# A change to a kernel

A Trainium2 kernel in raw Bass. Each change is traced through the code before it is run; then its result is given, and at the end why.

## The inputs

From the reference program:

~~~python
kernel_name = 'mk_gnn_preln_d1_gnn_r8_e1dc40'
_drawn_inputs = setup_inputs
def setup_inputs(seed: int=0):
    np.random.seed(seed)
    _w = jnp.asarray
    def _rec_inputs():
        import jax
        import jax.numpy as jnp
        _gk = jax.random.key(seed)
        x = -0.000202 + 1 * jax.random.normal(jax.random.fold_in(_gk, 1), (12500, 128), jnp.float32)
        src = jax.random.randint(jax.random.fold_in(_gk, 2), (200000,), 0, 12500, jnp.int32)
        dst = jax.random.randint(jax.random.fold_in(_gk, 3), (200000,), 0, 12500, jnp.int32)
        _o = jnp.argsort(dst, stable=True)
        src = src[_o]
        dst = dst[_o]
        edge_attr_128 = -8.16379e-05 + 0.999858 * jax.random.normal(jax.random.fold_in(_gk, 12), (200000, 128), jnp.float32)
        edge_weight = jax.random.uniform(jax.random.fold_in(_gk, 13), (200000,), jnp.float32, 0.0, 0.999998)
        return (x, src, dst, edge_attr_128, edge_weight)
    x, src, dst, edge_attr_128, edge_weight = _rec_inputs()
    def _L0_gnn_setup():
        import jax, jax.numpy as jnp
        import numpy as np
        N_NODES = 6250
        N_EDGES = 100000
        D = 128
        EPS = 1e-12
        key = jax.random.key(seed)
        ks = jax.random.split(key, 12)
        s = 1.0 / np.sqrt(D)
        return {'node_features': jax.random.normal(ks[0], (N_NODES, D), jnp.float32), 'edge_features': jax.random.normal(ks[1], (N_EDGES, D), jnp.float32), 'src': jax.random.randint(ks[2], (N_EDGES,), 0, N_NODES, jnp.int32), 'dst': jax.random.randint(ks[3], (N_EDGES,), 0, N_NODES, jnp.int32), 'edge_weight_raw': jax.random.uniform(ks[4], (N_EDGES,), jnp.float32), 'W_pool': jax.random.normal(ks[5], (D, D), jnp.float32) * s, 'b_pool': jnp.zeros((D,), jnp.float32), 'W1_self': jax.random.normal(ks[6], (D, D), jnp.float32) * s, 'W1_neigh': jax.random.normal(ks[7], (D, D), jnp.float32) * s, 'b1': jnp.zeros((D,), jnp.float32), 'W2_self': jax.random.normal(ks[8], (D, D), jnp.float32) * s, 'W2_neigh': jax.random.normal(ks[9], (D, D), jnp.float32) * s, 'b2': jnp.zeros((D,), jnp.float32)}
    _L0_gnn_all = _L0_gnn_setup()
    _L0_gnn_in = {k: v for k, v in _L0_gnn_all.items() if k in ('W_pool', 'b_pool', 'W1_self', 'W1_neigh', 'b1', 'W2_self', 'W2_neigh', 'b2')}
    del _L0_gnn_all
    return {'x': x, 'src': src, 'dst': dst, 'edge_attr_128': edge_attr_128, 'edge_weight': edge_weight, 'L0_gnn_W_pool': _L0_gnn_in['W_pool'], 'L0_gnn_b_pool': _L0_gnn_in['b_pool'], 'L0_gnn_W1_self': _L0_gnn_in['W1_self'], 'L0_gnn_W1_neigh': _L0_gnn_in['W1_neigh'], 'L0_gnn_b1': _L0_gnn_in['b1'], 'L0_gnn_W2_self': _L0_gnn_in['W2_self'], 'L0_gnn_W2_neigh': _L0_gnn_in['W2_neigh'], 'L0_gnn_b2': _L0_gnn_in['b2']}
def setup_inputs(seed=0):
    import zlib
    import numpy as np
    out = dict(_drawn_inputs(seed))
    spreads = {'L0_gnn_b_pool': (0.0, 0.8), 'L0_gnn_b1': (0.0, 0.8), 'L0_gnn_b2': (0.0, 0.1)}
    factors = {'edge_weight': 8.0, 'L0_gnn_W_pool': 8.0, 'L0_gnn_W1_neigh': 8.0, 'L0_gnn_W2_neigh': 8.0}
    for name, (base, spread) in spreads.items():
        noise = np.random.default_rng([zlib.crc32(name.encode()), seed]).standard_normal(out[name].shape)
        drawn = base * np.exp(spread * noise) if base else spread * noise
        out[name] = jnp.asarray(drawn.astype(out[name].dtype))
    for name, factor in factors.items():
        out[name] = (out[name] * factor).astype(out[name].dtype)
    return out
~~~

## The kernel

This version passes the check below. Parts that the changes do not touch are left out, as marked.

~~~python
from contextlib import ExitStack
import concourse.bass as bass
from concourse import mybir
P = 128
D = 128
N = 12500
E = 200000
NT = 98
NP = NT * P
TS = 1563
EP = TS * P
T = 16
NB = (TS + T - 1) // T
GT = 4
NGR = (NT + GT - 1) // GT
NG = 16
NX = 16
NS = 3
RW = D + 1
NRS = 3
# ... lines 21 to 31 stand in the diff
K1 = len(Q1) * NJ
# ... lines 33 to 40 stand in the diff
PICKS = {(phase, t + j * n // NJ): [] for phase, t, n in QUADS for j in range(NJ)}
# ... lines 42 to 77 stand in the diff
    return XAT[t] if t in XAT else K + AT[t]
# ... lines 79 to 84 left out
I32 = mybir.dt.int32
TWO = 0x40000000
U8 = mybir.dt.uint8
def tiles_of(g):
    if g >= NGR:
        return range(NGR * GT + (g - NGR) * GT, NGR * GT + (g - NGR + 1) * GT)
    return range(g * GT, min(g * GT + GT, NT))
# ... lines 92 to 102 stand in the diff
    return (OWN_FIRST + OWN_EACH * (g + 1)) // T + 1
def build(nc, x, src, srcq, srcr, dstx, ew, w_pool, b_pool, w1s, w1n, b1, w2s, w2n, b2, out):
    feat = nc.dram_tensor("feat_tab", (NP, D), F32).ap()
# ... lines 106 to 111 stand in the diff
        def sb(name, shape, dt=F32):
            return ctx.enter_context(nc.sbuf_tensor(name, shape, dt))
        def ps(name, shape, dt=F32):
            return ctx.enter_context(nc.psum_tensor(name, shape, dt))
        def sem(name):
            return ctx.enter_context(nc.semaphore(name))
        A = sb("A", [P, NT, D])
        AB = A[:, :, :].rearrange("p n d -> p (n d)").bitcast(BF16).rearrange("p (n k d) -> p n k d", k=2, d=D)
# ... lines 120 to 123 left out
        S = sb("S", [P, NS, T, RW])
        S2 = S[:, :, :, :].rearrange("p n t d -> p n (t d)")[:, :, 0:T * D].rearrange("p n (t d) -> p n t d", d=D)
        SR = (S, S2)
        TMP = S[:, NS - 1, :, :].rearrange("p t d -> p (t d)")[:, 0:TS]
# ... lines 128 to 143 stand in the diff
        WS = sb("WS", [P, TS])
        HL = sb("HL", [P, TS + 1])
        HB = HL[:, :].bitcast(BF16)[:, 0:TS]
# ... lines 147 to 152 stand in the diff
            for k in shape:
# ... lines 154 to 158 left out
        NR = part(NRS, GT, RW)
        NTT = part(2, GT, P)
        RST = part(3, GT, D)
        X = part(3, GT, D)
# ... lines 163 to 166 left out
        nident = sb("nident", [P, P], BF16)
        kcode = sb("kcode", [P, NJ])
# ... lines 169 to 171 left out
        F = sb("F", [P, 3, GT, D])
# ... lines 173 to 180 stand in the diff
        qi = sb("qi", [P, 1], I32)
# ... lines 182 to 193 left out
        iot = scr[:, :].bitcast(I32)
# ... lines 195 to 201 left out
        deg = sb("deg", [P, NT])
# ... lines 203 to 213 left out
        ki = rn[:, :].bitcast(I32)
        pT = [ps(f"pT{i}", [P, GT, P]) for i in range(2)]
        pM = [ps(f"pM{i}", [P, GT, D]) for i in range(2)]
# ... lines 217 to 223 stand in the diff
        s_srcx = sem("s_srcx")
# ... lines 225 to 238 left out
        s_fst = [sem(f"s_fst{i}") for i in range(3)]
# ... lines 240 to 249 left out
        s_mul = sem("s_mul")
# ... lines 251 to 257 left out
        s_oh = sem("s_oh")
        s_hist = sem("s_hist")
        s_hc = sem("s_hc")
        s_cum = sem("s_cum")
        s_e = sem("s_e")
        s_rp = sem("s_rp")
        s_rc = sem("s_rc")
# ... lines 265 to 275 left out
        s_rst = sem("s_rst")
# ... lines 277 to 284 left out
        s_qc = sem("s_qc")
        s_x2 = [sem(f"s_xx{i}") for i in range(3)]
        s_y = sem("s_y")
        s_si = [sem(f"s_si{i}") for i in range(2)]
# ... lines 289 to 295 stand in the diff
        s_qs = sem("s_qs")
        s_sp = sem("s_sp")
        s_sd = sem("s_sd")
        s_ring = [sem(f"s_ring{i}") for i in range(3)]
        s_os = [sem(f"s_os{i}") for i in range(3)]
        s_ost = [sem(f"s_ost{i}") for i in range(3)]
        def rows(tab, g):
            n = len(tiles_of(g))
            return tab[g * GT * P:(g * GT + n) * P, :].rearrange("(j p) d -> p j d", p=P)
        def uses(slot, n, of):
            return len(range(slot, of, n))
# ... lines 307 to 334 stand in the diff
            return A[:, g * GT:g * GT + len(tiles_of(g)), :]
        def in_quad(bank, n):
            return bank[:, 0:n * P].rearrange("p (k n) -> p k n", k=n)
# ... lines 338 to 348 left out
        def row_offsets(eng, k, p, name):
            regs = [eng.alloc_register(f"{name}{k}_{p + r}") for r in range(RL)]
            eng.load(regs, IX[k:k + 1, p:p + RL])
            return regs
# ... lines 353 to 357 left out
        def _(sp):
# ... lines 359 to 362 left out
            for i, n in enumerate(LOADS):
# ... lines 364 to 366 left out
                if i == 1:
                    sp.dma_start(W[:, 0, :], w_pool).then_inc(s_w, 16)
                    sp.dma_start(BB[:, :], b_pool.rearrange("(a d) -> a d", a=1).to_broadcast([P, D])).then_inc(s_bb, 16)
                if i == 3:
                    sp.dma_start(SRC[:, K:TS], src[:, K:TS]).then_inc(s_src, 16)
                    sp.dma_start(CUR[:, :], dstx[1:EP + 1].rearrange("(p t) -> p t", p=P)).then_inc(s_dst, 16)
                    sp.dma_start(PRV[:, :], dstx[0:EP].rearrange("(p t) -> p t", p=P)).then_inc(s_dst, 16)
# ... lines 374 to 381 stand in the diff
                sp.wait_ge(s_feat, g + 1)
                sp.dma_start(rows(feat, g), F[:, g % 3, 0:len(tiles_of(g)), :]).then_inc(s_fst[g % 3], 16)
            sp.wait_ge(s_qe, 1)
# ... lines 385 to 393 stand in the diff
                for r in range(RL):
                    p = i * RL + r
                    fetch_row(sp, GR[p:p + 1, k % NGS, :], phase, ahead[r], s_row[k % NGS])
            def store_blocks(phase):
# ... lines 398 to 401 left out
                load_chunk(phase, 0)
# ... lines 403 to 427 stand in the diff
                        sp.wait_ge(s_wc, b + 1)
                    sp.dma_start(tab[:, r[0]:r[-1] + 1, :], SR[phase][:, b % NS, 0:len(r), 0:w])\
                        .then_inc(s_sst[b % NS], 16)
            def load_nodes(g):
                if g >= 3:
                    sp.wait_ge(s_qt, g - 2)
                sp.dma_start(RST[:, g % 3, 0:len(tiles_of(g)), :], rows(htab, g)).then_inc(s_ring[g % 3], 16)
            def store_own(g):
                sp.wait_ge(s_qc, g + 1)
                sp.dma_start(rows(owntab, g), F[:, g % 3, 0:len(tiles_of(g)), :]).then_inc(s_os[g % 3], 16)
# ... lines 438 to 469 stand in the diff
                load_own(g)
            for g in range(NGR):
                sp.wait_ge(s_y, g + 1)
                sp.dma_start(rows(out, g), F[:, g % 3, 0:len(tiles_of(g)), :]).then_inc(s_ost[g % 3], 16)
# ... lines 474 to 540 left out
        def _(act):
# ... lines 542 to 556 left out
            for i in range(NGR + 3):
# ... lines 558 to 563 left out
                if i == 13:
                    act.wait_ge(s_m, 1)
# ... lines 566 to 573 stand in the diff
                    if p % RL == 0:
                        ahead[:] = row_offsets(act, len(RAT) + k, p, "arow")
                    fetch_row(act, GA[p:p + 1, k % NGS, :], phase, ahead[p % RL], s_arow[k % NGS])
            def multiply(phase, t):
# ... lines 578 to 597 left out
                if t % 4 == 0 and (phase or t >= 8):
                    act.wait_ge(s_cmb, phase * TS + max(t - 4, 0))
                act.activation(scaled(t), v, ACT.Copy, scale=EW[:, t:t + 1]).then_inc(s_mul, 1)
                if (phase, t) in TAKEN:
# ... lines 602 to 608 stand in the diff
            all_done(act, s_fst, NGR)
            for b in range(NB):
# ... lines 611 to 615 left out
                if b >= NS:
                    arrived(act, s_sst, b - NS)
                act.activation(S[:, b % NS, 0:len(r), D], WS[:, r[0]:r[-1] + 1], ACT.Copy).then_inc(s_wc, 1)
# ... lines 619 to 626 stand in the diff
                    normalise(NGR + b - 2)
                if 0 <= b - 5 < NGX - NGR:
                    rectify(NGR + b - 5)
            for g in range(NGR):
                r = tiles_of(g)
                act.wait_ge(s_rst, g + 1)
                for j in r:
                    ins = act.activation(F[:, g % 3, j % GT, :], RST[:, g % 3, j % GT, :], ACT.Square,
# ... lines 635 to 655 left out
        def _(dve):
            chain = [0]
            def link(ins):
                chain[0] += 1
                ins.then_inc(s_v, 1)
                dve.wait_ge(s_v, chain[0])
# ... lines 662 to 717 left out
            def prelude():
# ... lines 719 to 721 left out
                link(dve.tensor_scalar(WS[:, :], TMP[:, :], TMP[:, 0:1], None, ALU.is_equal, ALU.add,
                                       accum_out=cnt[:, :]))
# ... lines 724 to 732 stand in the diff
                dve.tensor_scalar(dg[:, 1, :], ident[:, :], TMP[:, TS - 1:TS], None, ALU.mult).then_inc(s_dg, 1)
# ... lines 734 to 738 left out
                link(dve.tensor_tensor_scan(cwx[:, 1:P + 1], abc[:, :], pC[:, P:2 * P], 0.0, ALU.mult, ALU.add))
# ... lines 740 to 745 stand in the diff
                b, i = t // T, t % T
# ... lines 747 to 750 left out
                elif i == 0 and phase:
                    dve.wait_ge(s_sst[b], 16 * uses(b, NS, NB))
# ... lines 753 to 759 left out
                if phase == 0:
                    ins = dve.scalar_tensor_tensor(out=o, in0=prev, scalar=C[:, t:t + 1], in1=g,
                                                   op0=ALU.add, op1=ALU.max)
                else:
                    ins = dve.scalar_tensor_tensor(out=o, in0=prev, scalar=M[:, t:t + 1], in1=g,
                                                   op0=ALU.mult, op1=ALU.add)
                ins.then_inc(s_cmb, 1)
            def one_hots(k):
                r = steps_of(k)
# ... lines 769 to 780 stand in the diff
                dve.wait_ge(s_hc, 1)
# ... lines 782 to 787 stand in the diff
                link(dve.scalar_tensor_tensor(out=ef[:, :], in0=inc[:, :], scalar=-1.0, in1=tot[:, :],
                                              op0=ALU.add, op1=ALU.subtract))
                link(dve.tensor_tensor(inc[:, :], ef[:, :], pC[:, 256:256 + NT], ALU.add))
                dve.tensor_scalar(eidx[:, :], inc[:, :], 0.0, None, ALU.max).then_inc(s_e, 1)
            def carry(phase):
                w = (abc, cbc)[phase == 0]
                dve.wait_ge(s_lt, phase + 1)
                dve.tensor_tensor_scan(CX[:, 1:P + 1], w[:, :], pC[:, 0:P], 0.0,
                                       (ALU.mult, ALU.add)[phase == 0],
                                       (ALU.add, ALU.max)[phase == 0]).then_inc(s_cx, 1)
# ... lines 798 to 800 left out
                dve.wait_ge(s_fg, 16 * (phase + 1))
# ... lines 802 to 841 stand in the diff
                if i == 0 and b == H0:
                    dve.wait_ge(s_hl, 1)
# ... lines 844 to 851 stand in the diff
                    stats(NGR + b - 1)
# ... lines 853 to 856 left out
            for b in range(NB):
                for t in steps_of(b):
                    combine(0, t)
                    for u, j in PICKS.get((0, t), ()):
# ... lines 861 to 867 stand in the diff
                for j in r:
# ... lines 869 to 873 left out
            def copy_rows(phase, g):
                n = len(tiles_of(g))
# ... lines 876 to 886 stand in the diff
                                                   op0=ALU.mult, op1=ALU.add)
                return ins
            for i in range(NGR + 1):
                if i >= 1:
# ... lines 891 to 893 left out
                    add_scaled(0, g, RST[:, g % 3, :, :]).then_inc(s_rst, 1)
# ... lines 895 to 903 left out
            dve.wait_ge(s_b, 96)
# ... lines 905 to 911 stand in the diff
                    pick(u, j)
            carry(1)
            for i in range(NGR + 1):
                if i >= 1:
# ... lines 916 to 921 left out
                    dve.scalar_tensor_tensor(out=F[:, g % 3, 0:n, :], in0=pM[g % 2][:, 0:n, :], scalar=0.0,
                                             in1=X[:, g % 3, 0:n, :], op0=ALU.max,
                                             op1=ALU.add).then_inc(s_y, 1)
                if i < NGR:
# ... lines 926 to 936 stand in the diff
                    pe.wait_ge(s_h0, g - 1 if g < NGR else g)
                for j in tiles_of(g):
                    ins = pe.transpose(pT[bank(g)][:, j % GT, :], raw(g)[:, j % GT, :], ident[:, :])
                ins.then_inc(s_tp, 1)
            def pool_features(g):
# ... lines 942 to 944 left out
                for j in tiles_of(g):
                    ins = project(pM[bank(g)][:, j % GT, :], turned(g)[:, j % GT, :], 0)
# ... lines 947 to 954 left out
            pe.wait_ge(s_b, 96)
            def histogram(k):
# ... lines 957 to 963 stand in the diff
                pe.wait_ge(s_ac, u + 1)
# ... lines 965 to 1001 stand in the diff
                    pe.matmul(pC[:, P:2 * P], ones[:, :], dg[:, 1, :], start=True, stop=True).then_inc(s_bc, 1)
                if 0 <= b - 3 < NGX - NGR:
# ... lines 1004 to 1018 stand in the diff
                pe.transpose(pC[:, 0:P], SR[phase][:, last // T % NS, last % T, 0:D], ident[:, :]).then_inc(s_lt, 1)
                pe.wait_ge(s_cx, phase + 1)
                pe.transpose(pC[:, P:2 * P], CX[:, 0:P], ident[:, :]).then_inc(s_cp, 1)
            def node_stage(phase, read):
                for g in range(NGR):
                    k = phase * NGR + g
                    for j in tiles_of(g):
                        arrived(pe, s_n, j, phase * NT)
                        ins = pe.transpose(pT[g % 2][:, j % GT, :], NR[:, g % NRS, j % GT, 0:D], ident[:, :])
# ... lines 1028 to 1031 left out
                    for j in tiles_of(g):
                        ins = project(pM[g % 2][:, j % GT, :], NTT[:, g % 2, j % GT, :], (2, 4)[phase])
                    ins.then_inc(s_mm, 1)
            carry(0)
            node_stage(0, s_rst)
            pe.wait_ge(s_hn, NGR)
# ... lines 1038 to 1044 stand in the diff
                ins.then_inc(s_qt, 1)
            def project_own(g):
                pe.wait_ge(s_qh, g + 1)
                if g >= 1:
                    pe.wait_ge(s_qc, g)
                n = len(tiles_of(g))
# ... lines 1051 to 1067 stand in the diff
                    g = OWN[t + AHEAD]
# ... lines 1069 to 1089 left out
    srcq = np.stack([srcs[:, list(quad_steps(u))].T.reshape(-1) for u in range(QN)])
# ... lines 1091 to 1104 left out
~~~

## The check

Each version is built for the chip and then run in the instruction-level simulator with its race detector on. The run must end, and the outputs must be finite and agree with the reference within bounds. A version can fail by a data race, a semaphore race, a deadlock, NaN or inf, wrong values, a read of memory that it has not written, or a refusal by the build. The simulator fills memory that was never written with NaN and refuses most reads of bytes that still belong to an earlier tile. The race detector takes semaphore waits and drains, with what follows from them, as order. Queue order serves between TensorE's matmuls and transposes, except in the row-tile case below; on another engine it does not order a compute instruction's write after an earlier compute instruction's read, whatever the distance. It also counts as data races, when nothing orders them, two engines on one PSUM bank and 32-partition quadrant, reads included; two matmuls from different row tiles of one tiling mode into one bank and quadrant; and two Pool instructions in which different Q7 cores both read or both write the same 16 partitions, the cores being counted from each operand's start partition. A wait on an engine's compute instruction covers its earlier compute instructions. Most reads of SBUF or PSUM bytes last written under another tensor's name are refused, padding included.

## Change 1, to the kernel above

~~~diff
--- before.py
+++ after.py
@@ -21,11 +21,12 @@
 K = 88
 LOADS = [1, 1, 2, 4, 5, 6, 6]
 NGX = NGR + K // GT
-XAT = {320 + 6 * i: i for i in range(K)}
+XAT = {128 + 6 * i: i for i in range(K)}
 SEQ = [t for t in range(TS) if t not in XAT]
 NJ = NT // 2
 SPL = 76
-Q1 = [(0, T * 55 + 80 * i, 80) for i in range(8)]
+SPL1 = 160
+Q1 = [(0, 568 + 68 * i, 68) for i in range(14)]
 Q2 = [(1, SPL + 62 * i, 62) for i in range(22)]
 QUADS = Q1 + Q2
 QN = len(QUADS)
@@ -33,8 +34,9 @@
 NHOT = 4
 def quad_steps(u):
     phase, t, n = QUADS[u]
-    t = (t + n + (20, 25)[phase]) // 4 * 4
-    t += 4 * (t % 16 == 8)
+    t = (t + n + 25) // 4 * 4
+    while t % 16 == 8 or phase == 0 and any(t + i in XAT for i in range(4)):
+        t += 4
     return range(t, t + 4)
 def quad_mul(u):
     return QUADS[u][0] * TS + quad_steps(u)[-1] + 1
@@ -42,36 +44,42 @@
 for u, (phase, t, n) in enumerate(QUADS):
     for j in range(NJ):
         PICKS[phase, t + j * n // NJ].append((u, j))
-STARTS = {(phase, t // T): u for u, (phase, t, n) in enumerate(QUADS)}
-TAKEN = {(phase, t + n + (3, 7)[phase]): u for u, (phase, t, n) in enumerate(QUADS)}
-READ = {(phase, t + n + (7, 11)[phase]): u for u, (phase, t, n) in enumerate(QUADS)}
+SOURCES = {(phase, t // T - 3): u for u, (phase, t, n) in enumerate(QUADS)}
+TAKEN = {(phase, t + n + 7): u for u, (phase, t, n) in enumerate(QUADS)}
+READ = {(phase, t + n + 11): u for u, (phase, t, n) in enumerate(QUADS)}
 SPLIT = [(g, k) for r in range(0, NGR, 2) for k in range(3) for g in range(r, min(r + 2, NGR))]
 SPLIT_AT = {gk: n for n, gk in enumerate(SPLIT)}
 assert len(SPLIT) < SPL
+SPLIT_STEPS = {SPL1 + 4 * n: n for n in range(len(SPLIT))}
 PAT = {(QUADS[u][0], t): (u, i) for u in range(QN) for i, t in enumerate(quad_steps(u))}
 RL = 16
 CH = P // RL
 NGS = 2
-def chunk_block(c):
-    return 7 * c // 16
-def row_step(p):
-    return 2 * p // 3
-ROWT = [T * (chunk_block(CH * k + CH - 1) + 2) + 9 for k in range(27)]
-ROWA = [T * ((row_step(P * (m + 1)) + 8 + T - 1) // T) + 11 for m in range(17)]
-RAT = {(phase, t): phase * len(ROWT) + k for phase in range(2) for k, t in enumerate(ROWT)}
-AAT = {(phase, t): phase * len(ROWA) + m for phase in range(2) for m, t in enumerate(ROWA)}
-ROWORD = list(RAT)
-ROWORDA = list(AAT)
-NCH = CH * len(ROWT)
+STEPS = (SEQ, range(TS))
+PER = 6.9
+RATE = 1.4
+def chunk_block(phase, c):
+    return STEPS[phase][int(PER * c)] // T
+def row_block(phase, m):
+    return (STEPS[phase][int(P * (m + 1) / RATE)] + 8 + T - 1) // T
+ROWT = [(phase, T * (chunk_block(phase, CH * k + CH - 1) + 2) + 9) for phase in range(2) for k in range(26)]
+ROWA = [(phase, T * row_block(phase, m) + 11) for phase in range(2) for m in range((15, 16)[phase])]
+RAT = {pt: k for k, pt in enumerate(ROWT)}
+AAT = {pt: m for m, pt in enumerate(ROWA)}
+NRT = [len([1 for ph, t in ROWT if ph == phase]) for phase in range(2)]
+NRA = [len([1 for ph, t in ROWA if ph == phase]) for phase in range(2)]
+ROWORD = ROWT
+ROWORDA = ROWA
+ORDER = [{t: n for n, t in enumerate(steps)} for steps in STEPS]
 BYROW = {**RAT, **AAT}
 assert all(t < TS and t not in XAT and (phase, t) not in PAT for phase, t in BYROW)
 assert len(BYROW) == len(RAT) + len(AAT) <= P
 GORD = [(0, t) for t in SEQ if (0, t) not in PAT and (0, t) not in BYROW] + \
     [(1, t) for t in range(TS) if (1, t) not in PAT and (1, t) not in BYROW]
-LT = 8
 SLOT = {pt: n for n, pt in enumerate(GORD)}
 AT = {t: n for n, t in enumerate(SEQ)}
 H0 = 3
+HE = 92
 def slot_of(phase, t):
     return SLOT.get((phase, t))
 def column(t):
@@ -92,11 +100,16 @@
 def steps_of(b):
     return range(b * T, min(b * T + T, TS))
 def hist_of(b):
-    return [k for k in (2 * (b - H0), 2 * (b - H0) + 1) if 0 <= k < NB]
+    early = 2 * (30 - H0)
+    if b < 30:
+        return [k for k in (2 * (b - H0), 2 * (b - H0) + 1) if k >= 0]
+    return [k for k in range(early, NB) if 30 + (k - early) * (HE - 30) // (NB - early) == b]
 AHEAD = 16
 OWN_FIRST, OWN_EACH = 120, 57
 OWN = {OWN_FIRST + OWN_EACH * g: g for g in range(NGR + 1)}
 assert max(OWN) + AHEAD < TS and OWN_FIRST > len(SPLIT) + AHEAD
+def own_groups(b):
+    return [g for g in range(3 * b, 3 * b + 3) if 0 <= g < NGR]
 def own_load_block(g):
     return (OWN_FIRST + OWN_EACH * g - AHEAD) // T - 2
 def own_store_block(g):
@@ -106,6 +119,7 @@
     htab = nc.dram_tensor("h_tab", (NP, D), F32).ap()
     scan1 = nc.dram_tensor("scan1", (EP, RW), F32).ap()
     scan2 = nc.dram_tensor("scan2", (EP, D), F32).ap()
+    own1tab = nc.dram_tensor("own1_tab", (NP, D), F32).ap()
     owntab = nc.dram_tensor("own_tab", (NP, D), F32).ap()
     codes = nc.dram_tensor("codes", (QN, 8 * P), BF16).ap()
     with ExitStack() as ctx:
@@ -128,16 +142,10 @@
         SRC = sb("SRC", [P, TS], I32)
         nh, nl = T * NT, T * P
         CP = sb("CP", [P, nh + nl])
-        SI = CP[:, 0:8 * P].bitcast(I32).rearrange("p (k n) -> p k n", k=2)
-        SE = CP[:, 0:8 * P].bitcast(BF16).rearrange("p (k n) -> p k n", k=2)
-        OH = CP[:, 8 * P:24 * P].rearrange("p (k j n) -> p k j n", k=2, j=2)
-        HOT = CP[:, 8 * P:24 * P].bitcast(BF16).rearrange("p (k n) -> p k n", k=NHOT)
-        ROWS = CP[:, 24 * P:28 * P]
-        kc = sb("kc", [P, NT])
         CUR = CP[:, 0:TS].bitcast(I32)
         PRV = CP[:, nh:nh + TS].bitcast(I32)
-        HI = CP[:, 0:nh].bitcast(BF16).rearrange("p (k t n) -> p k t n", k=2, t=T)
-        LO = CP[:, nh:nh + nl].bitcast(BF16).rearrange("p (k t n) -> p k t n", k=2, t=T)
+        HI = CP[:, 0:nh].bitcast(BF16).rearrange("p (k n t) -> p k n t", k=4, t=8)
+        LO = CP[:, nh:nh + nl].bitcast(BF16).rearrange("p (k n t) -> p k n t", k=4, t=8)
         EW = sb("EW", [P, TS])
         M = sb("M", [P, TS])
         C = sb("C", [P, TS])
@@ -147,6 +155,11 @@
         LB = HL[:, :].bitcast(BF16)[:, TS + 1:2 * TS + 1]
         U = sb("U", [P, K * D])
         XR = U[:, :].rearrange("p (k d) -> p k d", d=D)
+        LO1 = U[:, 0:NT * P // 2].bitcast(BF16).rearrange("p (n d) -> p n d", d=D)
+        PB = (U[:, NT * P // 2:NT * P // 2 + 28 * P], CP[:, 0:28 * P])
+        SE = [v[:, 0:8 * P].rearrange("p (k n) -> p k n", k=2) for v in PB]
+        HOT = [v[:, 8 * P:24 * P].bitcast(BF16).rearrange("p (k n) -> p k n", k=NHOT) for v in PB]
+        ROWS = [v[:, 24 * P:28 * P] for v in PB]
         at = [0]
         def part(*shape):
             n = 1
@@ -173,8 +186,7 @@
         FR = sb("FR", [P, RW])
         CX = sb("CX", [P, P + 1])
         W = sb("W", [P, 5, D])
-        BR = sb("BR", [1, D])
-        BO = sb("BO", [P, D])
+        BO = [sb(f"BO{i}", [P, D]) for i in range(2)]
         ident = sb("ident", [P, P])
         upper = sb("upper", [P, P])
         ones = sb("ones", [P, P])
@@ -217,7 +229,6 @@
         pH = ps("pH", [P, 512])
         pR = [ps(f"pR{i}", [P, 512]) for i in range(2)]
         pC = ps("pC", [P, 512])
-        PH16 = pH[:, :].bitcast(BF16)
         s_w = sem("s_w")
         s_b = sem("s_b")
         s_bb = sem("s_bb")
@@ -289,7 +300,6 @@
         s_o2 = sem("s_o2")
         s_od = sem("s_od")
         s_ac = sem("s_ac")
-        s_ft = [sem(f"s_ft{i}") for i in range(K // LT + 1)]
         s_pq = sem("s_pq")
         s_qi = sem("s_qi")
         s_qe = sem("s_qe")
@@ -307,28 +317,31 @@
         def all_done(eng, sems, of, times=1):
             for i, s in enumerate(sems):
                 eng.wait_ge(s, 16 * uses(i, len(sems), of) * times)
-        def arrived(eng, sems, i, of=0):
+        def arrived(eng, sems, i, of=0, times=1):
             n = len(sems)
-            eng.wait_ge(sems[i % n], 16 * (uses(i % n, n, of) + i // n + 1))
-        iota_ps = pC[:, 384:512]
-        def table_tile(phase, j):
-            if phase:
-                return A[:, j, :]
-            return XR[:, j, :] if j < K else HL[:, (j - K) * D:(j - K + 1) * D]
+            eng.wait_ge(sems[i % n], 16 * (times * uses(i % n, n, of) + i // n + 1))
+        iota2 = pC[:, :].bitcast(BF16).rearrange("p (n t) -> p n t", t=8)
         def bank(g):
             return g % 2 if g < NGR else 0
-        def low_tile(j):
+        def low_tile(phase, j):
+            if phase == 0:
+                return LO1[:, j, :]
             return LOU[:, j, :] if j < LU else LOH[:, j - LU, :]
-        def third(g, k):
+        def third(phase, g, k):
             r = tiles_of(g)
             a, c = r[0], r[-1] + 1
             if k < 2:
                 return AB[:, a:c, k, :]
+            if phase == 0:
+                return LO1[:, a:c, :]
             return LOU[:, a:c, :] if c <= LU else LOH[:, a - LU:c - LU, :]
         def scaled(t):
             return (pT, pM)[t // 4 % 2][1][:, t % 4, :]
         def picked(u):
-            return (pM[0][:, :, :].rearrange("p a b -> p (a b)"), pC[:, :])[u % 2]
+            second = (pR[0], pC)[QUADS[u][0]]
+            return (pM[0][:, :, :].rearrange("p a b -> p (a b)"), second[:, :])[u % 2]
+        def sources(phase):
+            return (pR[1], pH)[phase][:, :]
         def raw(g):
             if g >= NGR:
                 return XR[:, (g - NGR) * GT:(g - NGR + 1) * GT, :]
@@ -374,8 +387,8 @@
                     sp.dma_start(EW[:, :], ew.rearrange("(p t) -> p t", p=P)).then_inc(s_ew, 16)
                     sp.dma_start(IX[:, :], srcr).then_inc(s_ixl, 16)
                     sp.dma_start(QX[0:QN, 4 * P:8 * P].bitcast(I32), srcq).then_inc(s_qi, 16)
-            sp.dma_start(BR[:, :], b1.rearrange("(a d) -> a d", a=1)).then_inc(s_b, 16)
-            sp.dma_start(BO[:, :], b2.rearrange("(a d) -> a d", a=1).to_broadcast([P, D])).then_inc(s_b, 16)
+            for i, b in enumerate((b1, b2)):
+                sp.dma_start(BO[i][:, :], b.rearrange("(a d) -> a d", a=1).to_broadcast([P, D])).then_inc(s_b, 16)
             for i, w in enumerate((w1s, w1n, w2s, w2n)):
                 sp.dma_start(W[:, i + 1, :], w).then_inc(s_b, 16)
             for g in range(NGR):
@@ -385,9 +398,9 @@
             sp.dma_start(codes, QB[0:QN, :]).then_inc(s_qs, 16)
             ahead = []
             def load_chunk(phase, c):
-                ahead[:] = row_offsets(sp, phase * len(ROWT) + c // CH, c % CH * RL, "row")
+                ahead[:] = row_offsets(sp, phase * NRT[0] + c // CH, c % CH * RL, "row")
             def fetch_chunk(phase, c):
-                k, i = phase * len(ROWT) + c // CH, c % CH
+                k, i = phase * NRT[0] + c // CH, c % CH
                 if i == 0 and k >= NGS:
                     ph, before = ROWORD[k - NGS]
                     sp.wait_ge(s_mul, ph * TS + before + 1)
@@ -403,25 +416,22 @@
                 all_done(sp, (s_fst, s_hst)[phase], NGR)
                 for b in range(NB):
                     r = steps_of(b)
-                    for i in range(K // LT + 1):
-                        if (phase, b) == (0, feat_block(i)):
-                            load_feat(i)
-                    if (phase, b) == (0, QUADS[0][1] // T - 2):
-                        load_sources(0)
-                        load_sources(1)
-                    v = STARTS.get((phase, b), 0) + 1
-                    if 2 <= v < QN:
-                        sp.wait_ge(s_o2, (v - 2) * NJ + 1)
-                        load_sources(v)
+                    if (phase, b) in SOURCES:
+                        load_sources(SOURCES[phase, b])
+                    if phase == 0:
+                        for g in own_groups(b - 3):
+                            load_feat(g)
+                        for g in own_groups(b - 1):
+                            store_own1(g)
                     if phase:
                         for g in range(NGR):
                             if b == own_load_block(g):
                                 load_nodes(g)
                             if b == own_store_block(g):
                                 store_own(g)
-                    for c in [c for c in range(NCH) if chunk_block(c) == b]:
+                    for c in [c for c in range(CH * NRT[phase]) if chunk_block(phase, c) == b]:
                         fetch_chunk(phase, c)
-                        if c + 1 < NCH:
+                        if c + 1 < CH * NRT[phase]:
                             load_chunk(phase, c + 1)
                     sp.wait_ge(s_cmb, phase * TS + r[-1] + 1)
                     if phase == 0:
@@ -438,32 +448,41 @@
             def load_own(g):
                 sp.dma_start(RST[:, g % 3, 0:len(tiles_of(g)), :], rows(owntab, g)).then_inc(s_ring[g % 3], 16)
             def load_sources(u):
-                if QUADS[u][0]:
-                    sp.dma_start(SE[:, u % 2, :], codes[u:u + 1, :].to_broadcast([P, 8 * P])).then_inc(s_si[u % 2], 16)
-                else:
-                    sp.dma_start(SI[:, u % 2, :], srcq[u:u + 1, :].to_broadcast([P, 4 * P])).then_inc(s_si[u % 2], 16)
-            def feat_block(i):
-                return (last_use(i) // T if i < K // LT else QUADS[0][1] // T - 3) + 1
-            def last_use(i):
-                return max(t for t, k in XAT.items() if k // LT == i)
-            def load_feat(i):
-                a, c = i * LT, (i * LT + LT if i < K // LT else NT)
-                if i == 0:
-                    all_done(sp, s_fst, NGR)
-                if i < K // LT:
-                    sp.wait_ge(s_mul, last_use(i) + 1)
-                    to = XR[:, a:c, :]
+                phase = QUADS[u][0]
+                if phase == 0:
+                    sp.wait_ge(s_mul, max(t for t, i in XAT.items() if i * D < NT * P // 2 + 8 * P) + 1)
                 else:
                     sp.wait_ge(s_hist, NB)
-                    to = HL[:, 0:(c - a) * D].rearrange("p (j d) -> p j d", d=D)
-                sp.dma_start(to, feat[a * P:c * P, :].rearrange("(j p) d -> p j d", p=P)).then_inc(s_ft[i], 16)
+                if u >= 2:
+                    sp.wait_ge(s_o2, (u - 2) * NJ + 1)
+                sp.dma_start(SE[phase][:, u % 2, :].bitcast(BF16), codes[u:u + 1, :].to_broadcast([P, 8 * P]))\
+                    .then_inc(s_si[u % 2], 16)
+            def store_own1(g):
+                sp.wait_ge(s_rc, g + 1)
+                if g >= 3:
+                    arrived(sp, s_os, g - 3)
+                sp.dma_start(rows(own1tab, g), raw(g)).then_inc(s_os[g % 3], 16)
+            def load_feat(g):
+                arrived(sp, s_os, g)
+                if g >= 3:
+                    arrived(sp, s_ring, g - 3)
+                sp.dma_start(raw(g), rows(feat, g)).then_inc(s_ring[g % 3], 16)
+            def load_own1(g):
+                if g >= 3:
+                    sp.wait_ge(s_rst, g - 2)
+                sp.dma_start(X[:, g % 3, 0:len(tiles_of(g)), :], rows(own1tab, g)).then_inc(s_ring[g % 3], 16)
             store_blocks(0)
+            sp.wait_ge(s_od, K1)
+            for g in range(3):
+                load_own1(g)
             for g in range(NGR):
                 sp.wait_ge(s_hn, g + 1)
                 sp.dma_start(rows(htab, g), A[:, g * GT:g * GT + len(tiles_of(g)), :])\
                     .then_inc(s_hst[g % 3], 16)
+                if g + 3 < NGR:
+                    load_own1(g + 3)
             store_blocks(1)
-            all_done(sp, s_os, NGR)
+            all_done(sp, s_os, NGR, 2)
             sp.wait_ge(s_qt, NGR)
             for g in range(3):
                 load_x(g)
@@ -566,8 +585,11 @@
                     act.activation(C[:, :], M[:, :], ACT.Identity, scale=-NEG, bias=neg[:, 0:1]).then_inc(s_c, 1)
             ahead = []
             def fetch_rows(phase, t):
-                for q in [q for q in range(3 * t // 2, 3 * (t + 1) // 2) if q < P * len(ROWA)]:
-                    k, p = phase * len(ROWA) + q // P, q % P
+                if t not in ORDER[phase]:
+                    return
+                n = ORDER[phase][t]
+                for q in [q for q in range(int(RATE * n), int(RATE * (n + 1))) if q < P * NRA[phase]]:
+                    k, p = phase * NRA[0] + q // P, q % P
                     if p == 0 and k >= NGS:
                         ph, before = ROWORDA[k - NGS]
                         act.wait_ge(s_mul, ph * TS + before + 1)
@@ -602,7 +624,7 @@
                     u = TAKEN[phase, t]
                     act.wait_ge(s_od, (u + 1) * NJ)
                     act.wait_ge(s_pq, u)
-                    act.activation(ROWS, picked(u), ACT.Copy).then_inc(s_ac, 1)
+                    act.activation(ROWS[phase], picked(u), ACT.Copy).then_inc(s_ac, 1)
             act.wait_ge(s_ew, 16)
             act.wait_ge(s_h0, NGR)
             act.wait_ge(s_ix, 1)
@@ -619,8 +641,6 @@
                 if b == 1:
                     act.activation(HB[:, :], PRV, ACT.Copy)
                     act.activation(LB[:, :], CUR, ACT.Copy).then_inc(s_hl, 1)
-                act.wait_ge(s_rp, b + 1)
-                act.activation(A[:, b, :], pR[b % 2][:, 0:D], ACT.Copy).then_inc(s_rc, 1)
                 if 0 <= b - 1 < NGX - NGR:
                     deviation(NGR + b - 1)
                 if 0 <= b - 2 < NGX - NGR:
@@ -724,9 +744,10 @@
                 link(dve.tensor_tensor(ac[:, :], eqf[:, :], M[:, 0:1], ALU.mult))
                 dve.tensor_tensor(q[:, :], qb[:, :], cnt[:, :], ALU.add).then_inc(s_q, 1)
                 link(dve.tensor_tensor_scan(TMP[:, :], M[:, :], EW[:, :], 0.0, ALU.mult, ALU.add))
-                dve.tensor_copy(iota_ps, iot[:, :])
+                again = S[:, 1, :, :].rearrange("p t d -> p (t d)")[:, 0:4 * P]
+                dve.tensor_copy(again.bitcast(BF16).rearrange("p (n t) -> p n t", t=8),
+                                iot[:, :].unsqueeze(2).to_broadcast([P, P, 8]))
                 dve.tensor_scalar(nident[:, :], ident[:, :], -1.0, None, ALU.mult)
-                dve.tensor_copy(kc[:, :], ki[:, :])
                 dve.tensor_scalar(kcode[:, :].bitcast(I32), ki[:, :].rearrange("p (j k) -> p j k", k=2)[:, :, 1],
                                   16, TWO, ALU.logical_shift_left, ALU.bitwise_or)
                 dve.tensor_scalar(dg[:, 0, :], ident[:, :], ac[:, 0:1], None, ALU.mult)
@@ -740,6 +761,7 @@
                 link(dve.tensor_tensor(scr[:, :], cwx[:, 0:P], ident[:, :], ALU.mult))
                 link(dve.tensor_reduce(cw1[:, :], scr[:, :], mybir.AxisListType.X, ALU.add))
                 dve.tensor_scalar(CUR[:, :], CUR[:, :], 127, None, ALU.bitwise_and)
+                link(dve.tensor_copy(pC[:, :], again))
                 dve.tensor_tensor_scan(WS[:, :], M[:, :], EW[:, :], cw1[:, 0:1], ALU.mult,
                                        ALU.add).then_inc(s_ws, 1)
             def combine(phase, t):
@@ -769,12 +791,15 @@
                 n = len(r)
                 if k >= 2:
                     dve.wait_ge(s_hist, k - 1)
-                c = slice(r[0], r[-1] + 1)
-                dve.tensor_tensor(HI[:, k % 2, 0:n, :], HB[:, c].unsqueeze(2).to_broadcast([P, n, NT]),
-                                  iota_ps[:, 0:NT].unsqueeze(1).to_broadcast([P, n, NT]), ALU.is_equal)
-                dve.tensor_tensor(LO[:, k % 2, 0:n, :], LB[:, c].unsqueeze(2).to_broadcast([P, n, P]),
-                                  iota_ps.unsqueeze(1).to_broadcast([P, n, P]),
-                                  ALU.is_equal).then_inc(s_oh, 1)
+                for h in range(0, n, 8):
+                    m = min(8, n - h)
+                    c = slice(r[0] + h, r[0] + h + m)
+                    v = 2 * (k % 2) + h // 8
+                    dve.tensor_tensor(HI[:, v, :, 0:m], HB[:, c].unsqueeze(1).to_broadcast([P, NT, m]),
+                                      iota2[:, 0:NT, 0:m], ALU.is_equal)
+                    ins = dve.tensor_tensor(LO[:, v, :, 0:m], LB[:, c].unsqueeze(1).to_broadcast([P, P, m]),
+                                            iota2[:, :, 0:m], ALU.is_equal)
+                ins.then_inc(s_oh, 1)
             def run_ends():
                 dve.wait_ge(s_hist, NB)
                 dve.tensor_copy(deg[:, :], pH[:, 0:NT]).then_inc(s_hc, 1)
@@ -782,6 +807,7 @@
                 dve.tensor_scalar(has[:, :], deg[:, :], 1.0, None, ALU.min)
                 link(dve.tensor_scalar(ef[:, :], deg[:, :], 1.0, None, ALU.max))
                 link(dve.reciprocal(rdeg[:, :], ef[:, :]))
+            def run_indices():
                 dve.wait_ge(s_cum, 1)
                 link(dve.tensor_copy(tot[:, :], pC[:, 0:NT]))
                 link(dve.tensor_tensor_scan(inc[:, :], ones[:, 0:NT], tot[:, :], 0.0, ALU.mult, ALU.add))
@@ -802,40 +828,33 @@
                 dve.tensor_tensor(FR[:, 0:D], FR[:, 0:D], scr[:, :],
                                   (ALU.add, ALU.max)[phase == 0]).then_inc(s_ff, 1)
             def pick(u, j):
-                k = u * NJ + j
-                if QUADS[u][0]:
-                    pick_split(u, j, k)
-                    return
+                phase, k = QUADS[u][0], u * NJ + j
                 if j == 0:
                     arrived(dve, s_si, u)
                     dve.wait_ge(s_o2, k)
-                    link(dve.tensor_copy(pH[:, :], SI[:, u % 2, :]))
-                if k >= 2:
-                    dve.wait_ge(s_od, k - 1)
-                dve.tensor_tensor(OH[:, k % 2, :, :], pH[:, :].unsqueeze(1).to_broadcast([P, 2, 4 * P]),
-                                  kc[:, 2 * j:2 * j + 2].unsqueeze(2).to_broadcast([P, 2, 4 * P]),
+                    link(dve.tensor_copy(sources(phase), SE[phase][:, u % 2, :]))
+                if k >= NHOT:
+                    dve.wait_ge(s_od, max(phase * K1, k - NHOT + 1))
+                dve.tensor_scalar(HOT[phase][:, k % NHOT, :], sources(phase).bitcast(BF16), kcode[:, j:j + 1], None,
                                   ALU.is_equal).then_inc(s_o2, 1)
-            def pick_split(u, j, k):
-                if j == 0:
-                    arrived(dve, s_si, u)
-                    dve.wait_ge(s_o2, k)
-                    link(dve.tensor_copy(pH[:, :], SI[:, u % 2, :].bitcast(F32)))
-                dve.wait_ge(s_od, max(K1, k - NHOT + 1))
-                dve.tensor_scalar(HOT[:, k % NHOT, :], PH16[:, :], kcode[:, j:j + 1], None,
-                                  ALU.is_equal).then_inc(s_o2, 1)
-            def split(n):
+            def split(phase, n):
                 g, k = SPLIT[n]
-                if n == 0:
+                if n == 0 and phase:
                     all_done(dve, s_hst, NGR)
-                dve.wait_ge(s_sp, n + 1)
-                dve.tensor_copy(third(g, k), in_quad(pR[g % 2], len(tiles_of(g)))).then_inc(s_sd, 1)
+                dve.wait_ge(s_sp, phase * len(SPLIT) + n + 1)
+                dve.tensor_copy(third(phase, g, k), in_quad(pR[g % 2], len(tiles_of(g)))).then_inc(s_sd, 1)
+            def add_own1(g):
+                dve.wait_ge(s_rp, g + 1)
+                n = len(tiles_of(g))
+                dve.tensor_tensor(raw(g), in_quad(pR[g % 2], n), BO[0][:, :].unsqueeze(1).to_broadcast([P, n, D]),
+                                  ALU.add).then_inc(s_rc, 1)
             def keep_own(g):
                 dve.wait_ge(s_qp, g + 1)
                 if g >= 3:
-                    arrived(dve, s_os, g - 3)
+                    arrived(dve, s_os, g - 3, NGR)
                 n = len(tiles_of(g))
                 dve.tensor_tensor(F[:, g % 3, 0:n, :], in_quad(pR[1], n),
-                                  BO[:, :].unsqueeze(1).to_broadcast([P, n, D]), ALU.add).then_inc(s_qc, 1)
+                                  BO[1][:, :].unsqueeze(1).to_broadcast([P, n, D]), ALU.add).then_inc(s_qc, 1)
             def beside(b, i):
                 if i == T - 1 and b == 0:
                     prelude()
@@ -844,8 +863,15 @@
                 for k in hist_of(b):
                     if i == (3, 11)[k % 2]:
                         one_hots(k)
-                if i == 0 and b == H0 + NB // 2 + 1:
+                if (b, i) == (HE + 1, 12):
                     run_ends()
+                if (b, i) == (HE + 2, 6):
+                    run_indices()
+                for n, g in enumerate(own_groups(b)):
+                    if i == 4 * n + 2:
+                        add_own1(g)
+                if T * b + i in SPLIT_STEPS:
+                    split(0, SPLIT_STEPS[T * b + i])
                 if i == 1 and 0 <= b - 2 < NGX - NGR:
                     scales(NGR + b - 2)
                 if i == 5 and 0 <= b - 1 < NGX - NGR:
@@ -861,7 +887,7 @@
                         pick(u, j)
                     beside(b, t % T)
             carry(0)
-            dve.wait_ge(s_rc, NB)
+            dve.wait_ge(s_od, K1)
             def node_scales(g):
                 r = tiles_of(g)
                 c = slice(r[0], r[-1] + 1)
@@ -876,11 +902,10 @@
                 dve.wait_ge(s_mt, phase * NGR + g + 1)
                 dve.tensor_copy(NTT[:, g % 2, 0:n, :], pT[g % 2][:, 0:n, :]).then_inc(s_nt, 1)
             def own_part(phase, j):
-                return RST[:, j // GT % 3, j % GT, :] if phase else A[:, j, :]
+                return (X, RST)[phase][:, j // GT % 3, j % GT, :]
             def add_scaled(phase, g, to):
                 dve.wait_ge(s_mm, phase * NGR + g + 1)
-                if phase:
-                    arrived(dve, s_ring, g, NGR)
+                arrived(dve, s_ring, g, NGR, (1, 3)[phase])
                 for j in tiles_of(g):
                     ins = dve.scalar_tensor_tensor(out=to[:, j % GT, :], in0=pM[g % 2][:, j % GT, :],
                                                    scalar=(sc1, sc2)[phase][:, j:j + 1], in1=own_part(phase, j),
@@ -905,7 +930,7 @@
             for t in range(TS):
                 combine(1, t)
                 if t < len(SPLIT):
-                    split(t)
+                    split(1, t)
                 if OWN.get(t, 0) >= 1:
                     keep_own(OWN[t] - 1)
                 for u, j in PICKS.get((1, t), ()):
@@ -926,11 +951,8 @@
                     copy_rows(1, i)
         @block.tensor
         def _(pe):
-            def project(o, lhs, w, biased=False):
-                ins = pe.matmul(o, lhs, W[:, w, :], start=True, stop=not biased)
-                if biased:
-                    ins = pe.matmul(o, ones[0:1, :], BR[:, :], start=False, stop=True)
-                return ins
+            def project(o, lhs, w):
+                return pe.matmul(o, lhs, W[:, w, :], start=True, stop=True)
             def turn(g):
                 pe.wait_ge(s_norm, g + 1)
                 if g >= 2:
@@ -957,7 +979,8 @@
                 pe.wait_ge(s_oh, k + 1)
                 r = steps_of(k)
                 for i, t in enumerate(r):
-                    ins = pe.matmul(pH[:, 0:NT], LO[:, k % 2, i, :], HI[:, k % 2, i, :],
+                    v = 2 * (k % 2) + i // 8
+                    ins = pe.matmul(pH[:, 0:NT], LO[:, v, :, i % 8], HI[:, v, :, i % 8],
                                     start=(t == 0), stop=(t == TS - 1))
                 ins.then_inc(s_hist, 1)
             def read_picked(u):
@@ -965,37 +988,49 @@
                 if u >= 1:
                     pe.wait_ge(s_mul, quad_mul(u - 1))
                 for i in range(4):
-                    ins = pe.transpose(pT[0][:, i, :], ROWS[:, i * P:(i + 1) * P], ident[:, :])
+                    ins = pe.transpose(pT[0][:, i, :], ROWS[QUADS[u][0]][:, i * P:(i + 1) * P], ident[:, :])
                 ins.then_inc(s_pq, 1)
             def picks(phase, t):
                 for u, j in PICKS.get((phase, t), ()):
                     k = u * NJ + j
-                    if u == 0 and 2 * j % LT == 0 and 2 * j <= K:
-                        pe.wait_ge(s_ft[2 * j // LT], 16)
-                    if j == 0 and u == 0:
+                    if k == 0:
                         pe.wait_ge(s_add, NGX)
-                        pe.wait_ge(s_e, 1)
+                        pe.wait_ge(s_sd, len(SPLIT))
                     if j == 0 and u >= 2:
                         pe.wait_ge(s_ac, u - 1)
                     pe.wait_ge(s_o2, k + 1)
-                    if phase:
-                        for i in range(2):
-                            hot = HOT[:, k % NHOT, 4 * P * i:4 * P * (i + 1)]
-                            v = 2 * j + i
-                            pe.matmul(picked(u), AB[:, v, 0, :], hot, start=(v == 0), stop=False)
-                            pe.matmul(picked(u), AB[:, v, 1, :], hot, start=False, stop=False)
-                            ins = pe.matmul(picked(u), low_tile(v), hot, start=False, stop=(v == NT - 1))
-                        ins.then_inc(s_od, 1)
-                        continue
-                    pe.matmul(picked(u), table_tile(phase, 2 * j), OH[:, k % 2, 0, :], start=(j == 0), stop=False)
-                    pe.matmul(picked(u), table_tile(phase, 2 * j + 1), OH[:, k % 2, 1, :], start=False,
-                              stop=(j == NJ - 1)).then_inc(s_od, 1)
+                    for i in range(2):
+                        hot = HOT[phase][:, k % NHOT, 4 * P * i:4 * P * (i + 1)]
+                        v = 2 * j + i
+                        pe.matmul(picked(u), AB[:, v, 0, :], hot, start=(v == 0), stop=False)
+                        pe.matmul(picked(u), AB[:, v, 1, :], hot, start=False, stop=False)
+                        ins = pe.matmul(picked(u), low_tile(phase, v), hot, start=False, stop=(v == NT - 1))
+                    ins.then_inc(s_od, 1)
                 if (phase, t) in READ:
                     read_picked(READ[phase, t])
+            def project_own1(g):
+                if g >= 2:
+                    pe.wait_ge(s_rc, g - 1)
+                n = len(tiles_of(g))
+                for i, j in enumerate(tiles_of(g)):
+                    ins = project(in_quad(pR[g % 2], n)[:, i, :], A[:, j, :], 1)
+                ins.then_inc(s_rp, 1)
+            def split(phase, n):
+                g, k = SPLIT[n]
+                o = in_quad(pR[g % 2], len(tiles_of(g)))
+                done = phase * len(SPLIT)
+                if k:
+                    pe.wait_ge(s_sd, done + SPLIT_AT[g, k - 1] + 1)
+                    pe.matmul(o, nident[:, :], third(phase, g, k - 1), start=False, stop=True,
+                              skip_group_check=True).then_inc(s_sp, 1)
+                else:
+                    if phase == 0:
+                        pe.wait_ge(s_rc, NGR)
+                        arrived(pe, s_ring, g)
+                    if g >= 2:
+                        pe.wait_ge(s_sd, done + SPLIT_AT[g - 2, 2] + 1)
+                    pe.matmul(o, ident[:, :], raw(g), start=True, stop=True).then_inc(s_sp, 1)
             for b in range(NB):
-                if b >= 2:
-                    pe.wait_ge(s_rc, b - 1)
-                project(pR[b % 2][:, 0:D], A[:, b, :], 1, True).then_inc(s_rp, 1)
                 if b == 1:
                     pe.wait_ge(s_dg, 1)
                     pe.matmul(pC[:, 0:P], ones[:, :], dg[:, 0, :], start=True, stop=True)
@@ -1004,15 +1039,20 @@
                     turn(NGR + b - 3)
                 if 0 <= b - 4 < NGX - NGR:
                     pool_features(NGR + b - 4)
-                for k in hist_of(b):
-                    histogram(k)
-                if b == H0 + NB // 2 + 1:
-                    pe.wait_ge(s_hc, 1)
-                    pe.matmul(pC[:, 256:256 + NT], upper[:, :], deg[:, :], start=True, stop=True)
-                    pe.matmul(pC[:, 0:NT], ones[:, :], deg[:, :], start=True,
-                              stop=True).then_inc(s_cum, 1)
+                for g in own_groups(b):
+                    project_own1(g)
                 for t in steps_of(b):
                     picks(0, t)
+                    if t in SPLIT_STEPS:
+                        split(0, SPLIT_STEPS[t])
+                    for k in hist_of(b):
+                        if t % T == (7, 15)[k % 2]:
+                            histogram(k)
+                    if t == T * (HE + 2):
+                        pe.wait_ge(s_hc, 1)
+                        pe.matmul(pC[:, 256:256 + NT], upper[:, :], deg[:, :], start=True, stop=True)
+                        pe.matmul(pC[:, 0:NT], ones[:, :], deg[:, :], start=True,
+                                  stop=True).then_inc(s_cum, 1)
             def carry(phase):
                 pe.wait_ge(s_cmb, (phase + 1) * TS)
                 last = TS - 1
@@ -1038,7 +1078,7 @@
             def turn_own(g):
                 if g >= 1:
                     pe.wait_ge(s_qh, g)
-                arrived(pe, s_ring, g)
+                arrived(pe, s_ring, g, NGR, 2)
                 n = len(tiles_of(g))
                 for i in range(n):
                     ins = pe.transpose(in_quad(pR[0], n)[:, i, :], RST[:, g % 3, i, :], ident[:, :])
@@ -1051,17 +1091,9 @@
                 for i in range(n):
                     ins = project(in_quad(pR[1], n)[:, i, :], NTT[:, g % 2, i, :], 3)
                 ins.then_inc(s_qp, 1)
-            for n, (g, k) in enumerate(SPLIT):
-                o = in_quad(pR[g % 2], len(tiles_of(g)))
-                if k:
-                    pe.wait_ge(s_sd, SPLIT_AT[g, k - 1] + 1)
-                    pe.matmul(o, nident[:, :], third(g, k - 1), start=False, stop=True,
-                              skip_group_check=True).then_inc(s_sp, 1)
-                else:
-                    if g >= 2:
-                        pe.wait_ge(s_sd, SPLIT_AT[g - 2, 2] + 1)
-                    pe.matmul(o, ident[:, :], raw(g), start=True, stop=True).then_inc(s_sp, 1)
-            pe.wait_ge(s_sd, len(SPLIT))
+            for n in range(len(SPLIT)):
+                split(1, n)
+            pe.wait_ge(s_sd, 2 * len(SPLIT))
             for t in range(TS):
                 picks(1, t)
                 if t + AHEAD in OWN:
~~~

### Trace

1. The diff in order.
 - Constants: `XAT` starts at 128, not 320. `Q1` becomes 14 quads of 68 steps from 568. `SPL1 = 160`. `quad_steps` skips `XAT` steps. Row chunks are rescheduled per phase. `hist_of` is stretched to `HE = 92`. `own_groups` is new.
 - Buffers: `own1_tab` in DRAM; `SI`, `OH`, `kc`, `BR` go. `HI`/`LO` are re-laid as `(k n t)`, k=4, t=8. `LO1` and `PB[0]` lie in `U`. `BO` becomes two tensors.
 - PSUM: `iota2` fills all of `pC`; `sources(0)` is `pR[1]`; `picked` in phase 0 uses `pM[0]` and `pR[0]`.
 - SP: `store_own1`, `load_feat`, `load_own1`, with `s_os` and `s_ring` reused.
 - ACT: the copy of `pR` into `A` goes; `fetch_rows` follows `ORDER`.
 - DVE: `again`, one-hots in halves, `run_indices`, `add_own1`, `split(phase, n)`.
 - PE: `project_own1`, `split`, histogram placed inside the step loop, `s_hc` matmuls at `HE + 2`.

2. Sizes. NT=98, K=88, so NGR=25, NGX=47, NB=98. `U` has 88·128=11264 fp32. `LO1` takes 98·64=6272; `PB[0]` takes 28·128=3584, ending at 9856. It fits. `CP` has 16·98+16·128=3616, and `PB[1]` needs 3584. `HI` in bf16 is 3136 = 4·98·8 and `LO` is 4096 = 4·128·8. Shapes agree. New SBUF is one [P,D] less `kc` and `BR`, so about zero growth.

3. Step tables. Is the last `XAT` before the reuse of `U`? It is 128+6·87=650. `LO1` covers XR rows 0..48, last used at t=128+6·48=416. `SE[0]` extends to 6272+1024=7296 floats, row 56 (56·128=7168), t=464. `load_sources` waits on `s_mul` for i·128<7296, i≤56, hence 465. HOT ranges over 7296..9344, rows 57..72 (t=560); ROWS to 9856, row 76 (t=584). The first pick is at step 568, after DVE combine 568 in its own queue. But XR row 72 is read by ACT `scaled(560)`, and combine waits for the multiply output, so DVE at 568 follows mul 560. ROWS are written by ACT itself, after t=568+68+7=643; XR row 76 was read at 584 on ACT, and the wait on `s_od` needs picks made on DVE after combines of t≥584. That orders it.

4. But XR rows 77..87 occupy 9856..11264, beyond PB[0]. They remain until 650, untouched. `LO1` itself: phase-0 split writes start at step 160+4n. `SPLIT` has 75 entries, so steps 160 to 456. `third(0, g, 2)` writes LO1 tiles a:c, when k=2. Order: r pairs, k, then g in pair; pair r=0 has n=0..5, k=2 at n=4 (g=0), n=5 (g=1): step 176 writes LO1 tiles 0..3, floats 0..256, XR rows 0,1 (t=128,134). Does the schedule hold later? Pair index q: n=6q+4 writes tiles 8q..8q+3, floats to (8q+4)·64, XR rows up to 4q+1, used at 128+24q+6=134+24q. DVE does it at step 160+24q+16=176+24q. n=6q+5 writes rows 4q+2, 4q+3, used at 146+24q, written at 180+24q. Lead 34 or more. Is combine covering mul? Each combine must take its `scaled` value, so the write follows. For the last, g=24: n=72..74, tiles 96,97, n=74 at 456, rows 48 at 416. Fine.

5. XR is also written by the rectify path: `rectify(NGR + b - 5)` for b up to 26, t≈432. XR group i is raw; are XR rows read as projection outputs? Extra group g = NGR+b-3 at b transforms XR groups. XAT[128]=0 at block 8, where group 0 was rectified at b=5. For group h, rectify at b=5+h, t≈80+16h; its first use is at row 4h, t=128+24h. Lead grows: for h=0, 48 steps ahead. But `beside` and ACT order: ACT rectifies after the block's steps, or at 96. Fine. Yet LO1 writes into groups: XR rows 4q..4q+3 = group q, written by DVE at 176+24q; rectify at 16q+80..96. Already done.

6. Does `raw(g)` in phase 0 mean `A[:, g]` for g<25? Yes. The own sequence: `project_own1(g)` at block b for groups 3b..3b+2, reading `A` tiles as lhsT, from the normalised transposed features, as the old code did with `A[:, b, :]`. DVE `add_own1(g)` writes `raw(g)` in `A` at b step 4n+2; `s_rp`≥g+1 covers the reads. Blocks 0..8 hold 25 groups. SP `store_own1` in block b+1 waits `s_rc`≥g+1 and stores A to own1tab; `load_feat` in block b+3 waits that store, then reloads `feat` into A. The store reads, the load writes after `arrived(sp, s_os, g)`. Sound.

7. `load_feat` for g=24 is issued at block 11, t≥176 on SP. PE `split(0, 0)` at t=160 waits `s_rc`≥25 and `arrived(pe, s_ring, g)`; g=0 is loaded at block 3. Does a cycle arise? PE at 160 needs ring 0,1: issued early. Splitting g at n=6q; g=24 at step 448. SP at block b waits for `s_cmb` of block b's end before block b+1. For q=1, g=2,3 at 184; loaded by block 4. g=9..: loaded at b=6; g up to 24 at block 11, whose issue waits only cmb 176. Needed at 448. No cycle.

8. `k=0` of split overwrites `AB[:, a:c, 0, :]`, which aliases `A` fp32. Then `third(.,.,0)` written while raw read: `s_sp` follows the matmul read. k=1 writes AB second half. The residual accumulates in PSUM, so raw is not re-read. `AB` with k=2,d=D per tile is the tile's 128 floats. Sound; both halves are disjoint. PE pair banks `pR[g%2]`: g=0 in pR[0], g=1 in pR[1].

9. Do `pR` uses collide? own1 ends with `s_rc`≥25, waited at SPLIT k=0 in phase 0. The old per-block use of `pR` in phase 0 is gone. `sources(0)` = pR[1] is first written by DVE at t=568, after DVE's own last split at 456, which read pR[1] of g=23. PE writes to pR[1] finished by `s_sp`. `picked(0)`=pM[0], `picked(1)`=pR[0]: PE writes pR[0] at u=1, after PE waits `s_sd`≥75. pM[0] is also used by pool features with `bank(g)=0` for extra groups; `s_add`≥NGX is waited. `scaled` uses `pT[1]`, `pM[1]`. Fine. `read_picked` writes pT[0]; ok.

10. `s_si` and `s_o2`. `SOURCES` uses block t//16-3: 568//16-3=32 and 636//16-3=36; spacing 68 gives 14 distinct keys. Phase 1 starts 76+62i: block 1 for i=0 (76//16=4), then 138//16-3=5, all ≥0. `load_sources(0)` at SP block 32, t=512, waits mul 465: met. For u≥2 it waits `s_o2`≥(u-2)·49+1, the first pick of u-2. SE slot u%2 was read by the copy of u-2, linked before that pick. Last phase-0 quad: 568+68·13=1452, ends 1520, +11=1531, quad_steps start at 1545→1544, 1544%16=8→1548..1551 <1563. READ at 1531, good.

11. The codes: `s_qs` wait is on the store of all `QB[0:QN]`; is SP waiting before reading codes? The old path relied on a wait in left-out lines. QN is now 36 against 30. The first `codes` read now occurs in phase 0 at block 32, whereas before it was at block 90. `s_qs` is awaited where? Lines 395-402: `def store_blocks(phase)` then lines 398 to 401 left out. The SP stream calls `store_blocks(0)` after `sp.dma_start(codes, ...)`. The place is not printed. If the wait stood under `if phase`, it would be missed, but this cannot be read.

12. QX/QB row 0:QN, 36≤128 partitions. The input array `srcq` follows `quad_steps`. Row-block assert: 52+31=83≤128. ROWT last: phase 0 c=207, SEQ[int(6.9·207)=1428]=1516, block 94, T·96+9=1545; is it in PAT (1548..1551)? No. ROWA phase 0 m=14: 1920/1.4=1371→SEQ 1459+8+15=1482//16=92, 1483. Phase 1 m=15: 2048/1.4=1462→1485//16=92→1483. In PAT? Assert covers it. But phase-1 steps %16==9 or 11; quad ranges begin at multiples of 4 other than 8 mod 16, so 8..11 is never covered. XAT are even, rows odd.

13. `hist_of`: b<30 gives k≤53 at b=29; early=54. Then k=54..97 spread over 30..91. The one-hots write HI/LO in `CP` until block 91, while PB[1] is phase 1. At phase 1 `load_sources` waits `s_hist`≥NB. `run_ends` at block 93, PE cumulative at t=1504 = block 94 step 0, DVE indices at block 94 step 6. `s_hc` is set at 93 step 12, before. `pC` holds `iota2` until then, read by one-hots on DVE; PE overwrites at 94 after `s_hc`, later in DVE order. No alias with `picked` in phase 0.

14. `pC` earlier: DVE writes all of `pC` through `again` in prelude after reading pC[:,P:2P] for `cwx`. It reads pC[:, 0:P] in left-out lines; `again` is in `S[:, 1]`, slot 1, 4·128=512 floats. Prelude runs at b=0, i=15; slot 1 is next used in block 1. ACT writes `S[:, 1, :, D]` (column 128 of each row) for b=1: `act.activation(S[:, b % NS, 0:len(r), D], WS[...])`. Is that ordered after DVE's read of `again`? ACT reads WS, which is written by the scan that does `s_ws`, after `link(dve.tensor_copy(pC, again))`. For b=1, ACT waits `s_ws` presumably before column writes; any first WS read must. `again` occupies floats 0..511 including columns 128, 257, 386. The link precedes `s_ws`. Closed. PE's pC matmul: `s_bc` before. The race with PE at b=1 is done. DVE combine at t=16 writes slot 1 after the linked copy.

15. `bitcast(BF16)` of 512 floats gives 1024 = 128·8; iota int32 cast to bf16, ≤127 exact. One-hot operands: HB unsqueezed [P,NT,m] and `iota2` PSUM. One tensor input from PSUM. `LO[:, v, :, i%8]` lhsT with step 8 is legal in dim 1. bf16 reads from PSUM are legal by the Trainium skill's PSUM page; the writes to pC are fp32. NaN patterns: pairs (n,n) as fp32, e.g. bf16 127 twice, are finite; a copied fp32 subnormal arises only for 0x0000. Fine. `sources` codes carry TWO, as in phase 1.

16. ROWS phase 0 read by PE `read_picked` in fp32 as before; `s_pq` ordering unchanged. HOT: k≥4 waits `s_od`≥max(phase·K1, k-3). K1=14·49=686. In phase 1 k≥686: waits all. Good.

17. Between phases: DVE waits `s_od`≥K1, and `pM`, `pR` are reused. Phase 0 node stage: X slots loaded with own1 by SP after `s_od`≥K1. Is X in a `part` region overlapping? `X = part(3, GT, D)` with NR, NTT, RST; `at` lays the shape over a left-out base. If that base were `U`/`HL`, `X` would be written after `s_od`≥K1; but ROWS/`read_picked` or the LO1 tables are then over too, or HL after `s_hist`. But `s_pq` of the last quad is at t=1531, and PE's read of ROWS is not covered by `s_od`. SP has passed all `s_cmb` in `store_blocks(0)` to TS, and quad 13's muls at 1551 follow `s_pq`. Closed. If the base were `S` or `XR`, own waits apply; not printed.

18. A is overwritten by h after copying: `add` writes RST and ACT normalises to A. Picks in phase 0 read AB until `s_od`. `s_ring` counts: phase 0 load_feat and load_own1 each 25; then `arrived(dve, s_ring, g, NGR, 1)` phase 0; turn_own with 2; phase 1 with 3 (feat, own1, nodes, then own). `load_nodes` is third, times=2. `load_own` fourth, times=3. Consistent. `load_feat` issues g with `arrived(g-3)`, and load_own1 g=0..2 follows full feats: PE waited for each feat. SP waits `s_rst`≥g-2 for slot reuse. A race on `s_ring[g%3]` between feat's last and own1's first: `s_od`≥K1 implies all splits. `load_nodes` waits `s_qt` for g≥3; first three follow `s_hn`. Closed. `s_os` similarly: own1 25, then own 25; `keep_own` with of=NGR, all_done times 2. First phase-1 `store_own` follows feat loads that waited each arrival up to 24. Good.

19. `load_x` in the last stage writes X; own1 X reads ended long before. `BO[0]` read by DVE `add_own1` at b=0: is `s_b` waited before that by DVE? Printed DVE has `dve.wait_ge(s_b, 96)` only before phase 1. PE waits `s_b, 96` before its loop, and `add_own1` waits `s_rp`≥1 from a matmul after that. Six DMAs, 96. Closed transitively.

20. Forecast. The riskiest access is XR memory reused as `LO1`; the `s_mul`/combine chain with 34 steps of lead closes it. Left unread: the `s_qs` wait, ACT's wait on `s_ws` and the base of `part`. No printed line yields a failure, so a pass is the likeliest result.

Verdict before the run: it passes the check (chance of passing: 66 in 100).

### Result

The version passed the check. It also gave the right result on a Trainium2 chip.

## Why change 1 passed

A near version failed with a semaphore race:

~~~text
SemaphoreRace: SP (I-278) waits for semaphore $238 s_os0 >= 16, which can be met by SP (I-186) (incremented it to 16) and also by SP (I-272) (incremented it to 48): on hardware the wait may pass after either.
~~~

From that version to this one:

~~~diff
--- before.py
+++ after.py
@@ -420,8 +420,8 @@
                         load_sources(SOURCES[phase, b])
                     if phase == 0:
+                        for g in own_groups(b - 3):
+                            load_feat(g)
                         for g in own_groups(b - 1):
                             store_own1(g)
-                        for g in own_groups(b - 3):
-                            load_feat(g)
                     if phase:
                         for g in range(NGR):
@@ -460,4 +460,6 @@
             def store_own1(g):
                 sp.wait_ge(s_rc, g + 1)
+                if g >= 3:
+                    arrived(sp, s_os, g - 3)
                 sp.dma_start(rows(own1tab, g), raw(g)).then_inc(s_os[g % 3], 16)
             def load_feat(g):
~~~

The weak place is the reuse of `s_os`. Three semaphores serve 25 stores to `own1tab`, and `load_feat(g)` overwrites `raw(g)` in `A` once `arrived(sp, s_os, g)` passes. That wait must mean that store g has finished reading `A`.

In the near version `store_own1` did not wait for the slot's previous store. Stores 0, 3 and 6 raise `s_os[0]` to 16, 32 and 48, and in block 3 the SP issues store 6 before `load_feat(0)` waits for 16. The message says just this: the wait for `s_os0 >= 16` can be met by I-186 (to 16) and also by I-272 (to 48). I-186 is likely store 0 and I-272 likely store 6.

In the passing version `if g >= 3:` / `arrived(sp, s_os, g - 3)` makes the SP see 16 before it issues store 3 and 32 before store 6. At most one store per slot is then in flight, and the wait in `load_feat(0)` is for a count already seen. The loads also move ahead of the stores, so store 6 is issued after `load_feat(0)`.

The rule comes from the message. The Trainium skill's DMA page gives the chip's reason: two DMAs in flight on one semaphore can fill each other's count. Neither hunk was run alone.

The trace in hindsight. Steps 6 and 18 decided the `s_os` matter, but only by order and counts; neither names the wait in `store_own1` on g-3, so the reason was incomplete.

Step 9 is false: "last split at 456, which read pR[1] of g=23". The split at 456 is n=74, g=24, in `pR[0]`; the last of g=23 is n=71, at 444.

Step 13 is false: "k=54..97 spread over 30..91". For k=97, 43·62//44 is 60, so the last block is 90, and HI/LO are written until block 90, not 91.

Step 15 is false in a detail: "a copied fp32 subnormal arises only for 0x0000". The pair of two 0x0000 is fp32 zero, and the pair for any n from 1 to 127 is a normal number, so no subnormal arises.

Steps 11, 14 and 17 rested on left-out lines: the `s_qs` wait, ACT's wait on `s_ws`, and the base of `part`. The pass settles these for the checker.

To carry over. When DMA stores rotate over a few semaphores and a later wait names one store's count, check that each later store on that slot is ordered after that wait, or after the completion of the stores that the wait counts.
